# A change to a kernel

A Trainium2 kernel in raw Bass. Each change is traced through the code before it is run; then its result is given, and at the end why.

## The inputs

From the reference program:

~~~python
kernel_name = 'mk_macaron_d1_jaxref_r8_7b8864'
_drawn_inputs = setup_inputs
def setup_inputs(seed: int=0):
    np.random.seed(seed)
    _w = jnp.asarray
    def _L0_attn_setup():
        import jax, jax.numpy as jnp
        import numpy as np
        B, S, E, H, G = (2, 256, 256, 16, 4)
        D = E // H
        key = jax.random.key(seed)
        ks = jax.random.split(key, 7)
        scale = 1.0 / np.sqrt(E)
        x = jax.random.normal(ks[0], (B, S, E), dtype=jnp.float32)
        Wq = jax.random.normal(ks[1], (H, E, D), dtype=jnp.float32) * scale
        bq = jax.random.normal(ks[2], (H, D), dtype=jnp.float32) * 0.02
        Wk = jax.random.normal(ks[3], (G, E, D), dtype=jnp.float32) * scale
        bk = jax.random.normal(ks[4], (G, D), dtype=jnp.float32) * 0.02
        Wv = jax.random.normal(ks[5], (G, E, D), dtype=jnp.float32) * scale
        bv = jax.random.normal(ks[6], (G, D), dtype=jnp.float32) * 0.02
        return {'x': x, 'Wq': Wq, 'bq': bq, 'Wk': Wk, 'bk': bk, 'Wv': Wv, 'bv': bv}
    _L0_attn_in = _L0_attn_setup()
    def _L0_ffn_setup():
        import jax, jax.numpy as jnp
        import numpy as np
        H, I, E = (256, 512, 8)
        B, S = (2, 256)
        key = jax.random.key(seed)
        ks = jax.random.split(key, 5)
        scale = 0.02
        return {'hidden_states': jax.random.normal(ks[0], (B, S, H), dtype=jnp.float32), 'router_w': jax.random.normal(ks[1], (H, E), dtype=jnp.float32) * scale, 'gate_w': jax.random.normal(ks[2], (E, H, I), dtype=jnp.float32) * scale, 'up_w': jax.random.normal(ks[3], (E, H, I), dtype=jnp.float32) * scale, 'down_w': jax.random.normal(ks[4], (E, I, H), dtype=jnp.float32) * scale}
    _L0_ffn_in = _L0_ffn_setup()
    _d = {'L0_attn_x': _L0_attn_in['x'], 'L0_attn_Wq': _L0_attn_in['Wq'], 'L0_attn_bq': _L0_attn_in['bq'], 'L0_attn_Wk': _L0_attn_in['Wk'], 'L0_attn_bk': _L0_attn_in['bk'], 'L0_attn_Wv': _L0_attn_in['Wv'], 'L0_attn_bv': _L0_attn_in['bv'], 'L0_ffn_router_w': _L0_ffn_in['router_w'], 'L0_ffn_gate_w': _L0_ffn_in['gate_w'], 'L0_ffn_up_w': _L0_ffn_in['up_w'], 'L0_ffn_down_w': _L0_ffn_in['down_w']}
    _x0 = _d['L0_attn_x']
    _d['L0_attn_x'] = jax.random.normal(jax.random.fold_in(jax.random.key(seed), 1), (8, 256, 256), dtype=_x0.dtype)
    del _x0
    return _d
def setup_inputs(seed=0):
    import zlib
    import numpy as np
    out = dict(_drawn_inputs(seed))
    spreads = {}
    factors = {'L0_attn_bq': 8.0,
     'L0_attn_bk': 8.0,
     'L0_ffn_router_w': 4.376,
     'L0_ffn_gate_w': 4.08,
     'L0_ffn_up_w': 4.045,
     'L0_ffn_down_w': 4.043}
    for name, (base, spread) in spreads.items():
        noise = np.random.default_rng([zlib.crc32(name.encode()), seed]).standard_normal(out[name].shape)
        drawn = base * np.exp(spread * noise) if base else spread * noise
        out[name] = jnp.asarray(drawn.astype(out[name].dtype))
    for name, factor in factors.items():
        out[name] = (out[name] * factor).astype(out[name].dtype)
    return out
~~~

## The kernel

This version passes the check below. Parts that the changes do not touch are left out, as marked.

~~~python
from contextlib import ExitStack, nullcontext
import concourse.bass as bass
import numpy as np
from concourse import mybir
F32 = mybir.dt.float32
BF16 = mybir.dt.bfloat16
I32 = mybir.dt.int32
ALU = mybir.AluOpType
ACT = mybir.ActivationFunctionType
AX = mybir.AxisListType
P = 128
B, S, H = 8, 256, 256
T = B * S
NT = T // P
C = H // P
TB = S // P
NE, I = 8, 512
IC = I // P
NS = NT + NE - 1
WE = 3 * C * I
NH, NG, D = 16, 4, 16
# ... lines 22 to 28 left out
KROWS = len(Q_PART) * D
# ... lines 30 to 35 left out
CONST = {"ident": P, "desc": NE, "lower": NE * NE, "jrow": NS, "toks": NT * 2}
CONST_AT = dict(zip(CONST, np.cumsum([0] + list(CONST.values())[:-1]).tolist()))
CONST_N = sum(CONST.values())
CONSTB = {"identb": P, "before": P, "ones": P, "iota": P, "mask": HG * P}
CONSTB_AT = dict(zip(CONSTB, np.cumsum([0] + list(CONSTB.values())[:-1]).tolist()))
CONSTB_N = sum(CONSTB.values())
def split_partitions(a, n):
    (row, p), *cols = a.ap
    return bass.AP(a.tensor, a.offset, [[row * (p // n), n], [row, p // n], [1, int(np.prod([c for _, c in cols]))]])
def constants():
    p = np.arange(P)
    f = np.zeros((P, CONST_N), np.float32)
    b = np.zeros((P, CONSTB_N), np.float32)
    def put(a, at, name, v):
        v = np.asarray(v, np.float32).reshape(-1, np.asarray(v).shape[-1])
        a[:, at[name]:at[name] + v.shape[1]] = v
    put(f, CONST_AT, "ident", np.eye(P))
    put(f, CONST_AT, "desc", NE - np.arange(NE)[None])
    put(f, CONST_AT, "lower", (np.arange(NE)[None, :] < np.arange(NE)[:, None]).reshape(1, -1))
    put(f, CONST_AT, "jrow", np.arange(NS)[None])
    toks = np.zeros((P, NT, 2))
    toks[:, :, 0] = P * np.arange(NT)[None] - PAD
    toks[:, :, 1] = p[:, None]
    put(f, CONST_AT, "toks", toks.reshape(P, -1))
    put(b, CONSTB_AT, "identb", np.eye(P))
    put(b, CONSTB_AT, "before", p[:, None] < p[None, :])
    put(b, CONSTB_AT, "ones", np.ones((1, P)))
# ... lines 63 to 69 stand in the diff
            return ctx.enter_context(nc.sbuf_tensor(name, shape, dt))
        def sem(name):
            return ctx.enter_context(nc.semaphore(name))
        def dram(name, shape, dt=F32):
            return nc.dram_tensor(name, shape, dt).ap()
        lnrows = dram("lnrows", (T, H))
        rows = dram("rows", (T, 2 * H))
        x2d = dram("x2d", (T, H))
        ffn_out = [x2d, out]
        W = sb("W", [P, NE * WE])
        xt = sb("xt", [P, NT, H])
        xn = sb("xn", [P, 2, TB, H])
        xnT = sb("xnT", [P, 2, C, S])
        xnr = sb("xnr", [P, TB, H])
# ... lines 84 to 91 stand in the diff
        cf = sb("cf", [P, CONST_N])
        cb = sb("cb", [P, CONSTB_N], BF16)
        bn = sb("bn", [P, NT, 6])
        mv = sb("mv", [P, NT, 2])
        ve = sb("ve", [P, NT])
        hv = sb("hv", [P, NT], I32)
        rs = sb("rs", [P, NT], I32)
        nw = sb("nw", [P, NT])
        lg = sb("lg", [P, NT, NE])
        sg = sb("sg", [P, NT, NE])
        mx = sb("mx", [P, NT])
        eq = sb("eq", [P, NT, NE])
        pm = sb("pm", [P, NT])
        oh = sb("oh", [P, NT, NE], BF16)
        tot = sb("tot", [P, NE], I32)
        ntl = sb("ntl", [P, NE], I32)
        lw = sb("lw", [P, NE, NE])
        bt = sb("bt", [P, 3, NE])
        rk = sb("rk", [P, NT, NE])
        pos = sb("pos", [P, NT])
        eg = sb("eg", [1, NS, NE])
        ef = sb("ef", [1, 2, NS])
        eoff = sb("eoff", [1, NS + 1], I32)
        ip = sb("ip", [P, 3, NT], I32)
        jt = sb("jt", [P, NT])
# ... lines 117 to 122 left out
        J5 = sb("J5", [P, NT, 5, NS], BF16)
        sl = sb("sl", [P, 5, NS])
        tf = sb("tf", [P, 2, NS])
        sidx = sb("sidx", [P, NS], I32)
        gidx = sb("gidx", [P, NS], I32)
        mp2 = sb("mp2", [P, 2, NS])
        area = sb("area", [P, QB * (NH + NG) * S // 2])
        xn0 = area[:, 0:NT * H].rearrange("p (t f) -> p t f", t=NT)
        lgT = area[0:NE, NT * H:NT * H + T]
        def part(at, *shape):
            n = int(np.prod(shape))
            names = "abc"[:len(shape)]
            v = area[:, at:at + n]
            if len(shape) > 1:
                v = v.rearrange(f"p ({' '.join(names)}) -> p {' '.join(names)}",
                                **dict(zip(names, shape)))
            return v, at + n
        xg, used = part(0, XG, 2 * H)
        xT, used = part(used, 2, C, P)
        sil, used = part(used, 2, I)
        hh, used = part(used, 2, I)
        hT, used = part(used, 2, IC, P)
        ob, area_ffn = part(used, OB, H)
        q32 = sb("q32", [P, 2, S])
        qr = sb("qr", [P, 2, S])
# ... lines 148 to 153 stand in the diff
        Qs = area[:, 0:half].bitcast(BF16).rearrange("p (r h s) -> p r h s", r=QB, h=NH)
        Ks = area[:, half:].bitcast(BF16).rearrange("p (r h s) -> p r h s", r=QB, h=NG)
        V = sb("V", [P, VB, TB, NG, 2 * D])
        mxa = sb("mxa", [P, 2, TB, NH])
        nmx = sb("nmx", [P, TB, NH], BF16)
        mT = sb("mT", [NH, S], BF16)
        fin = sb("fin", [1, 2])
        PT = sb("PT", [P, 2, 3 * 512])
        OT = sb("OT", [P, 2, S])
        rc = sb("rc", [P, TB, HG])
        at = sb("at", [P, TB, HG * D])
        bank = [ctx.enter_context(nc.psum_tensor(f"bank{i}", [P, 512], F32)) for i in range(8)]
        bankm = bank[6][:, 0:P].bitcast(BF16)
        def cst(name):
            return cf[:, CONST_AT[name]:CONST_AT[name] + CONST[name]]
        def cstb(name):
            return cb[:, CONSTB_AT[name]:CONSTB_AT[name] + CONSTB[name]]
        ident, identb = cst("ident"), cstb("identb")
        rsf = rs[:].bitcast(F32)
        s_x = [sem(f"s_x{b}") for b in range(B)]
        s_cst = sem("s_cst")
        s_aw = sem("s_aw")
        s_w = [sem(f"s_w{i}") for i in range(NE // EARLY)]
        s_x2 = [sem(f"s_x2_{b}") for b in range(B)]
# ... lines 178 to 190 left out
        s_ls = [sem(f"s_ls{l}") for l in range(2)]
        s_ex = [sem(f"s_ex{l}") for l in range(2)]
        s_oh = [sem(f"s_oh{l}") for l in range(2)]
        s_rk = [sem(f"s_rk{l}") for l in range(2)]
        s_va = [sem(f"s_va{l}") for l in range(2)]
        s_jj = [sem(f"s_jj{l}") for l in range(2)]
        s_r5 = [sem(f"s_r5{l}") for l in range(2)]
        s_rj = [sem(f"s_rj{l}") for l in range(2)]
        s_sl = [sem(f"s_sl{l}") for l in range(2)]
        s_ix = [sem(f"s_ix{l}") for l in range(2)]
        f_g = [[sem(f"f_g{l}_{i}") for i in range(XG)] for l in range(2)]
        f_gx = [sem(f"f_gx{i}") for i in range(XG)]
        f_s = [[sem(f"f_s{l}_{i}") for i in range(OB)] for l in range(2)]
        f_xp = [sem(f"f_xp{l}") for l in range(2)]
        f_xs = [sem(f"f_xs{l}") for l in range(2)]
        f_gp = [sem(f"f_gp{l}") for l in range(2)]
        f_up = [sem(f"f_up{l}") for l in range(2)]
        f_si = [sem(f"f_si{l}") for l in range(2)]
        f_h = [sem(f"f_h{l}") for l in range(2)]
        f_hp = [sem(f"f_hp{l}") for l in range(2)]
        f_hs = [sem(f"f_hs{l}") for l in range(2)]
        f_y = [sem(f"f_y{l}") for l in range(2)]
        f_o = [sem(f"f_o{l}") for l in range(2)]
        a_q = sem("a_q")
        a_kv = sem("a_kv")
# ... lines 216 to 221 stand in the diff
        a_ql = sem("a_ql")
        a_qs = [sem(f"a_qs{i}") for i in range(QB)]
        a_a = sem("a_a")
        a_am = sem("a_am")
        a_nm = sem("a_nm")
        a_mp = sem("a_mp")
        a_ms = sem("a_ms")
        a_mq = [sem(f"a_mq{i}") for i in range(QB)]
        a_st = sem("a_st")
        a_e = sem("a_e")
        a_pm = sem("a_pm")
        a_o = sem("a_o")
        a_os = sem("a_os")
        a_ot = sem("a_ot")
        a_x3 = sem("a_x3")
        s_fin = [sem(f"s_fin{l}") for l in range(2)]
        block = ctx.enter_context(nc.Block())
        LN_GROUPS = (((0, 1), (1, 3), (3, 5), (5, B)), ((0, 1), (1, 4), (4, 5)))
        def tiles(k, i):
            b0, b1 = LN_GROUPS[k][i]
            return TB * b0, TB * b1
        def ln_sums(k, t, seen):
            if t % TB == 0:
                nc.vector.wait_ge((s_x, s_x2)[k][t // TB], 16)
# ... lines 246 to 362 left out
        def ln_transpose(k, b, ps):
            src = (xn0[:, TB * b:TB * b + TB], xn[:, b % 2], xnr[:])[k]
            nc.tensor.wait_ge(s_xn[k], TB * (b + 1))
            o = ps[:].rearrange("p (c s) -> p c s", c=C)
            for i in range(TB):
                for c in range(C):
                    last = nc.tensor.transpose(o[:, c, i * P:(i + 1) * P],
                                               src[:, i, c * P:(c + 1) * P], ident)
            last.then_inc(s_xp[k], 1)
        def ln_evacuate(k, b, ps):
            nc.scalar.wait_ge(s_xp[k], b + 1)
            dst = xnT[:, b % 2] if k < 2 else xnrT[:]
            nc.scalar.copy(dst, ps[:].rearrange("p (c s) -> p c s", c=C)).then_inc(s_xs[k], 1)
        def logits(b, ps):
            src = xnrT[:]
            nc.tensor.wait_ge(s_xs[2], b + 1)
            for i in range(TB):
                for c in range(C):
                    last = nc.tensor.matmul(ps[:, i * NE:(i + 1) * NE], src[:, c, i * P:(i + 1) * P],
                                            wr[:, c, :], start=(c == 0), stop=(c == C - 1))
            last.then_inc(s_lp[1], 1)
        def logits_rows(b):
# ... lines 385 to 387 left out
            for c in range(C):
                last = nc.tensor.matmul(bank[4 + b % 2][0:NE, 0:S], wr[:, c, :], xnT[:, b % 2, c, :],
                                        start=(c == 0), stop=(c == C - 1))
            last.then_inc(s_lr, 1)
        def logits_rows_copy(b):
            nc.scalar.wait_ge(s_lr, b + 1)
            nc.scalar.copy(lgT[:, S * b:S * b + S], bank[4 + b % 2][0:NE, 0:S]).then_inc(s_lt, 1)
        def logits_turn():
            nc.tensor.wait_ge(s_lt, B)
            for t in range(NT):
                last = nc.tensor.transpose(bank[4][:, t * NE:(t + 1) * NE], lgT[:, t * P:(t + 1) * P],
                                           ident[0:NE, 0:NE])
            last.then_inc(s_lp[0], 1)
        def logits_copy(b, ps):
            nc.vector.wait_ge(s_lp[1], b + 1)
            nc.vector.tensor_copy(lg[:, TB * b:TB * b + TB, :],
                                  ps[:, 0:TB * NE].rearrange("p (t e) -> p t e", e=NE)).then_inc(s_ls[1], 1)
        def rows_written(eng, l):
            eng.wait_ge(s_row[l], 16 * (l + 1) * B)
        def write_rows(eng, l, b):
            k = 2 * l
            src = xn0[:, TB * b:TB * b + TB] if k == 0 else xnr[:]
            dst = (lnrows, rows)[l][S * b:S * b + S, :].rearrange("(t p) f -> p t f", p=P)
            eng.wait_ge(s_xn[k], TB * (b + 1))
            if l == 1:
                eng.dma_start(dst[:, :, 0:H], xt[:, TB * b:TB * b + TB, :]).then_inc(s_row[l], 16)
            eng.dma_start(dst[:, :, l * H:l * H + H], src).then_inc(s_row[l], 16)
# ... lines 415 to 496 left out
        def route_act(l, i):
            t0, t1 = ROUTE_TILES[l][i]
            nc.scalar.wait_ge(s_ls[l], t1 // TB)
            nc.scalar.activation(sg[:, t0:t1], lg[:, t0:t1], ACT.Exp, scale=-1.0).then_inc(s_ex[l], 1)
        def warm(n=WARM, ps=bank[3]):
            for i in range(n):
                nc.tensor.matmul(ps[:], identb, cstb("mask"), start=True, stop=True)
# ... lines 504 to 547 left out
        def gather(l, j, k):
            if l == 0:
                gather_from(lnrows, xg[:, k % XG, H:], j, f_g[0][k % XG])
            else:
                gather_from(rows, xg[:, k % XG, :], j, f_g[1][k % XG])
        def gather_x(j, k):
            gather_from(x, xg[:, k % XG, 0:H], j, f_gx[k % XG])
# ... lines 555 to 593 left out
        def ffn_transpose(l, n):
# ... lines 595 to 598 left out
            for c in range(C):
                last = pe.transpose(bank[5][:, c * P:(c + 1) * P],
                                    xg[:, n % XG, H + c * P:H + (c + 1) * P], ident)
            last.then_inc(f_xp[l], 1)
        def ffn_transpose_hidden(l, n):
# ... lines 604 to 607 left out
            for i in range(IC):
                last = pe.transpose(bank[4][:, i * P:(i + 1) * P], hh[:, n % 2, i * P:(i + 1) * P], ident)
            last.then_inc(f_hp[l], 1)
        def ffn_gate_up(l, j, off):
# ... lines 612 to 616 left out
            for m, done in ((0, f_gp), (1, f_up)):
                for c in range(C):
                    last = pe.matmul(bank[2 * m + j % 2][:], xT[:, j % 2, c, :],
                                     W[:, bass.ds(off + (m * C + c) * I, I)],
                                     start=(c == 0), stop=(c == C - 1))
                last.then_inc(done[l], 1)
        def ffn_down(l, n, off):
# ... lines 624 to 627 left out
            for i in range(IC):
                last = pe.matmul(bank[6 + n % 2][:, 0:H], hT[:, n % 2, i, :],
                                 W[:, bass.ds(off + 2 * C * I + i * H, H)],
# ... lines 631 to 664 left out
        def ffn_act(l):
            a = nc.scalar
            def copy_hidden(n):
# ... lines 668 to 670 left out
                a.copy(hT[:, n % 2], bank[4][:].rearrange("p (i s) -> p i s", i=IC)).then_inc(f_hs[l], 1)
# ... lines 672 to 679 left out
        def ffn_dve(l):
            v = nc.vector
            def copy_tile(n):
# ... lines 683 to 685 left out
                v.tensor_copy(xT[:, n % 2], bank[5][:, 0:H].rearrange("p (c s) -> p c s", c=C)).then_inc(f_xs[l], 1)
            def finish(n):
# ... lines 688 to 691 left out
                    v.wait_ge(f_s[l][n % OB], 16 * (n // OB))
                v.scalar_tensor_tensor(out=ob[:, n % OB, :], in0=bank[6 + n % 2][:, 0:H],
                                       scalar=mp2[:, 1, n:n + 1], in1=xg[:, n % XG, 0:H],
                                       op0=ALU.mult, op1=ALU.add).then_inc(f_o[l], 1)
            def step(j):
                if j == 0:
                    copy_tile(0)
                if j + 1 < NS:
                    copy_tile(j + 1)
                v.wait_ge(f_si[l], j + 1)
                v.wait_ge(f_up[l], j + 1)
                if j >= 2:
                    v.wait_ge(f_hp[l], j - 1)
                v.tensor_tensor(hh[:, j % 2, :], sil[:, j % 2, :], bank[2 + j % 2][:], ALU.mult).then_inc(f_h[l], 1)
                if j >= 1:
                    finish(j - 1)
            ffn_steps(v, tiles_used(v, l), step, lambda j: finish(j - 1))
        def a_proj_q(b, ps=bank[7], halves=(0, 1)):
            pe = nc.tensor
            if 0 in halves:
                pe.wait_ge(s_xs[1], b + 1)
            for m in halves:
                for c in range(C):
                    last = pe.matmul(ps[:, m * S:(m + 1) * S], wq_s[:, c, m * P:(m + 1) * P],
# ... lines 716 to 735 stand in the diff
            if b >= 1:
                a.wait_ge(a_qr, 2 * b)
            for m in range(2):
                last = a.activation(q32[:, m, :], ps[:, m * S:(m + 1) * S], ACT.Identity,
                                    bias=bq_s[:, m:m + 1])
            last.then_inc(a_q32, 1)
        def a_split_act2(b):
            a = nc.scalar
            if b >= 2:
                a.wait_ge(a_qs[(b - 2) % QB], stacks_written(b - 2))
            a.wait_ge(a_q32, b + 1)
            a.copy(qp[:, b % 2, 0], q32[:]).then_inc(a_qh, 1)
            a.wait_ge(a_k32, b + 1)
            a.copy(kp[:, b % 2, 0], k32[:]).then_inc(a_qh, 1)
        def a_split_act3(b):
            a = nc.scalar
            a.wait_ge(a_qr, 2 * b + 1)
            a.copy(qp[:, b % 2, 1], qr[:]).then_inc(a_qm, 1)
            a.wait_ge(a_qr, 2 * b + 2)
            a.copy(kp[:, b % 2, 1], kr[:]).then_inc(a_qm, 1)
        def a_split_dve(b, ps=bank[6]):
            v = nc.vector
            v.wait_ge(a_kv, b + 1)
# ... lines 759 to 764 stand in the diff
                            ALU.add).then_inc(a_v, 1)
        def a_split_dve2(b, v=nc.vector):
            v.wait_ge(a_qh, 2 * b + 1)
            if b >= 1:
                v.wait_ge(a_ql, 2 * b)
            v.tensor_tensor(qr[:], q32[:], qp[:, b % 2, 0], ALU.subtract).then_inc(a_qr, 1)
            v.wait_ge(a_qh, 2 * b + 2)
            v.tensor_tensor(kr[:], k32[:], kp[:, b % 2, 0], ALU.subtract).then_inc(a_qr, 1)
        def a_split_dve3(b, v=nc.vector):
            v.wait_ge(a_qm, 2 * b + 1)
            v.tensor_tensor(qp[:, b % 2, 2], qr[:], qp[:, b % 2, 1], ALU.subtract).then_inc(a_ql, 1)
            v.wait_ge(a_qm, 2 * b + 2)
            v.tensor_tensor(kp[:, b % 2, 2], kr[:], kp[:, b % 2, 1], ALU.subtract).then_inc(a_ql, 1)
        def a_stack(sp, b, parts=range(3)):
            r = b % QB
            if b >= QB and 0 in parts:
                sp.wait_ge(a_st, 3 * NG * (b - QB + 1))
                sp.dma_start(Qs[KROWS:KROWS + 1, r], zrow.rearrange("o (h s) -> o h s", h=NH)).then_inc(a_qs[r], 16)
            for part in parts:
                ready = (a_qh, a_qm, a_ql)[part]
                sp.wait_ge(ready, 2 * b + 1)
                third = qp[:, b % 2, part].rearrange("p m s -> p (m s)")
                for k in [k for k, q in enumerate(Q_PART) if q == part]:
                    sp.dma_start(Qs[k * D:k * D + D, r].rearrange("d h s -> d (h s)"),
# ... lines 789 to 791 left out
                for k in [k for k, q in enumerate(K_PART) if q == part]:
                    sp.dma_start(Ks[k * D:k * D + D, r].rearrange("d g s -> d (g s)"), third).then_inc(a_qs[r], 16)
# ... lines 794 to 800 left out
        def a_max_pe(m, u):
# ... lines 802 to 815 left out
            else:
                for h in range(2):
                    pe.matmul(o[:, h * S:(h + 1) * S], Qs[:, r, HG * g + 2 * (u - 1) + h, P:S],
                              Ks[:, r, g, :], start=(h == 0), stop=False)
                last = pe.matmul(o[:].rearrange("p (h k) -> p h k", h=2)[:, :, P:S], identb,
# ... lines 821 to 842 left out
        def a_neg_pe(b):
            pe = nc.tensor
            pe.wait_ge(a_nm, b + 1)
            for i in range(TB):
                last = pe.transpose(bankm[0:NH, i * P:(i + 1) * P], nmx[:, i, :], identb)
            last.then_inc(a_mp, 1)
        def a_neg_copy(b):
            v = nc.vector
            v.wait_ge(a_mp, b + 1)
            if b >= 1:
                v.wait_ge(a_mq[(b - 1) % QB], 16 * ((b - 1) // QB + 1))
            v.tensor_copy(mT[:], bankm[0:NH, 0:S]).then_inc(a_ms, 1)
        def a_scores(n, u):
# ... lines 856 to 866 left out
            else:
                rhs = Qs[:, r, HG * g:HG * g + HG, P:S]
# ... lines 869 to 871 left out
        def a_exp(n, u):
# ... lines 873 to 876 left out
            a.activation(PT[:, n % 2, u * 512:(u + 1) * 512], bank[u][:], ACT.Exp,
                         scale=D ** -0.5).then_inc(a_e, 1)
# ... lines 879 to 885 left out
        def a_values(n):
# ... lines 887 to 889 left out
            pe.wait_ge(a_v, b + 1)
            if n >= 1:
                pe.wait_ge(a_os, n)
            c0 = (n % 2) * S
            for h in range(HG):
                pe.matmul(bank[5][32 * h:32 * h + 32, c0:c0 + S], V[:, b % VB, 0, g, :],
                          PT[:, n % 2, h * S:(h + 1) * S], start=True, stop=False, tile_position=(0, 32 * h))
            for h in range(HG):
                last = pe.matmul(bank[5][32 * h:32 * h + 32, c0 + P:c0 + S], V[:, b % VB, 1, g, :],
# ... lines 899 to 901 left out
        def a_values_copy(n):
# ... lines 903 to 906 left out
            a.copy(OT[:, n % 2, :], bank[5][:, (n % 2) * S:(n % 2) * S + S]).then_inc(a_os, 1)
        def a_heads_pe(n):
# ... lines 909 to 912 left out
            for i in range(TB):
                last = pe.transpose(bank[7][:, i * P:(i + 1) * P], OT[:, n % 2, i * P:(i + 1) * P], ident)
            last.then_inc(a_ot, 1)
        heads = bank[7][:, 0:S].rearrange("p (t h d) -> p t h d", t=TB, h=HG)
        def a_heads_sum(n, seen):
            nc.vector.wait_ge(a_ot, n + 1)
            mark(nc.vector.reciprocal(rc[:], heads[:, :, :, D]), seen)
        def a_heads_div(n, seen):
            nc.vector.wait_ge(dve, seen[0])
            mark(nc.vector.tensor_tensor(at[:].rearrange("p t (h d) -> p t h d", h=HG), heads[:, :, :, 0:D],
                                         rc[:].unsqueeze(3).to_broadcast([P, TB, HG, D]), ALU.mult), seen)
        def a_heads_add(n, seen):
            b, g = divmod(n, NG)
            nc.vector.wait_ge(dve, seen[0])
            xs = xt[:, TB * b:TB * b + TB, HG * D * g:HG * D * (g + 1)]
            nc.vector.tensor_tensor(xs, xs, at[:], ALU.add).then_inc(a_x3, 1)
        PRO_T = (bank[6], bank[0], bank[6], bank[6])
        PRO_Q = (bank[7], bank[1], bank[7])
        PRO_KV = (bank[5], bank[2], bank[5])
        @block.sync
        def _(sp):
            for b in range(B):
                sp.dma_start(xt[:, TB * b:TB * b + TB, :],
                             x[S * b:S * b + S, :].rearrange("(t p) f -> p t f", p=P)).then_inc(s_x[b], 16)
            def load_expert(e):
                w = W[:, e * WE:(e + 1) * WE]
                for m, src in enumerate((gate[e], up[e])):
                    sp.dma_start(w[:, m * C * I:(m + 1) * C * I].rearrange("p (c n) -> p c n", c=C),
                                 src.rearrange("(c p) n -> p c n", p=P)).then_inc(s_w[e // EARLY], 16)
                sp.dma_start(w[:, 2 * C * I:].rearrange("p (i n) -> p i n", i=IC),
                             down[e].rearrange("(i p) n -> p i n", p=P)).then_inc(s_w[e // EARLY], 16)
            load_expert(0)
            for b in range(B):
                write_rows(sp, 0, b)
            for e in range(1, EARLY):
                load_expert(e)
            for e in range(EARLY, NE):
# ... lines 950 to 957 stand in the diff
            rows_written(sp, 0)
            for b in range(B):
                sp.dma_start(xt[:, TB * b:TB * b + TB, :],
                             x2d[S * b:S * b + S, :].rearrange("(t p) f -> p t f", p=P)).then_inc(s_x2[b], 16)
            a_stack(sp, 0)
            a_stack(sp, 1)
            a_stack(sp, 2, (0, 1))
            a_max_row(sp, 0)
            a_stack(sp, 2, (2,))
            for b in range(B):
                if b + 1 < B:
                    a_max_row(sp, b + 1)
                if b + 3 < B:
                    a_stack(sp, b + 3)
        @block.gpsimd
        def _(p):
            seen = [0]
            nc.gpsimd.memset(V[:], 0.0).then_inc(s_const, 1)
            p.wait_ge(s_const, 1)
            nc.gpsimd.memset(V[:, :, :, :, D:D + 1], 1.0).then_inc(s_const, 1)
            p.wait_ge(s_const, 2)
            for i in range(1, len(LN_GROUPS[0]) - 1):
                ln_newton(0, i, seen)
            p.wait_ge(s_rs[0], len(LN_GROUPS[0]) - 1)
# ... lines 982 to 997 left out
                if n + 1 < NG * B:
                    a_mask(n + 1)
                b, g = divmod(n, NG)
                if g < TB and b + 4 < B:
                    ln_apply(1, b + 4, p, (g,))
                if g == 2 and b + 3 < B:
                    a_split_dve3(b + 3, p)
                if g == 3:
                    round_newton(b, seen)
            ffn_pool(1)
        @block.scalar
        def _(a):
            for dst, src in ((cf[:], constf), (wr[:], router.rearrange("(c p) e -> p c e", p=P)),
                             (cb[:], constb)):
                a.dma_start(dst, src).then_inc(s_cst, 16)
            for b in range(B):
                if b >= 2:
                    a.wait_ge(s_lr, b - 1)
                ln_evacuate(0, b, bank[6 + b % 2])
                if b >= 1:
                    logits_rows_copy(b - 1)
            logits_rows_copy(B - 1)
            route_act(0, 0)
            ffn_act(0)
# ... lines 1022 to 1027 stand in the diff
            for u in range(3):
                a_exp(0, u)
            for n in range(NG * B):
                b, g = divmod(n, NG)
                more = n + 1 < NG * B
                prep = b + 3 < B
                if more:
                    a_exp(n + 1, 0)
                if prep and g == 1:
                    a_split_act2(b + 3)
                if prep and g == 2:
                    a_split_act3(b + 3)
                if more:
                    a_exp(n + 1, 1)
                    a_exp(n + 1, 2)
                if g == 2 and b >= 2:
                    ln_evacuate(2, b - 2, bank[6])
                    write_rows(a, 1, b - 2)
# ... lines 1046 to 1051 stand in the diff
            write_rows(a, 1, B - 2)
            route_act(1, 0)
            ln_evacuate(2, B - 1, bank[6])
            write_rows(a, 1, B - 1)
            route_act(1, 1)
            ffn_act(1)
        @block.vector
        def _(v):
            seen = [0]
            for t in range(*tiles(0, 0)):
                ln_sums(0, t, seen)
            ln_stats(0, 0, seen)
            ln_newton(0, 0, seen, v)
            for i in range(1, len(LN_GROUPS[0]) + 1):
                if i < len(LN_GROUPS[0]):
                    ln_stats(0, i, seen)
                if i == len(LN_GROUPS[0]) - 1:
                    ln_newton(0, i, seen, v)
                else:
                    for b in range(*LN_GROUPS[0][i - 1]):
                        ln_apply(0, b)
                if i + 1 < len(LN_GROUPS[0]):
                    for t in range(*tiles(0, i + 1)):
                        ln_sums(0, t, seen)
            v.wait_ge(s_lp[0], 1)
            v.tensor_copy(lg[:], bank[4][:, 0:NT * NE].rearrange("p (t e) -> p t e", e=NE)).then_inc(s_ls[0], B)
# ... lines 1078 to 1084 left out
            ln_newton(1, 0, seen, v)
            ln_apply(1, 0)
            ln_stats(1, 1, seen)
            v.wait_ge(s_const, 4)
            for t in range(*tiles(1, 2)):
                ln_sums(1, t, seen)
            ln_apply(1, 1)
            a_split_dve(0, PRO_KV[0])
            a_split_dve2(0)
            a_split_dve3(0)
            ln_stats(1, 2, seen)
            a_split_dve(1, PRO_KV[1])
            for m in range(NG + 3):
                for u in range(3):
                    a_max_dve(m, u)
                if m == 1:
                    ln_apply(1, 3)
                if m == 2:
                    a_split_dve(2, PRO_KV[2])
                if m == 3:
                    a_neg_dve(0)
                    a_neg_copy(0)
            for n in range(NG * B):
                b, g = divmod(n, NG)
                m = n + NG + 3
                more = m < NG * B
                prep = b + 3 < B
                if g == 1 and prep:
                    a_split_dve(b + 3)
                if n >= 2:
                    a_heads_sum(n - 2, seen)
                if more:
                    a_max_dve(m, 0)
                if n >= 2:
                    a_heads_div(n - 2, seen)
                if g == 2 and b >= 1:
                    round_stats_done(b, seen)
                if g == 1 and b + 1 < B:
                    a_neg_copy(b + 1)
                if g == 3 and b >= 2:
                    logits_copy(b - 2, bank[6])
                if n >= 2:
                    a_heads_add(n - 2, seen)
                if more:
                    a_max_dve(m, 1)
                if g == 2:
                    round_aggr(b, seen)
                if g == 1 and prep:
                    a_split_dve2(b + 3)
                if g == 2:
                    round_eps(b, seen)
                if more:
                    a_max_dve(m, 2)
                if g == 2:
                    round_half(b, seen)
                if g == 0 and b + 1 < B:
                    a_neg_dve(b + 1)
                if g == 0 and b + 5 < B:
                    round_stats_next(b, seen)
                if g == 0 and b >= 2:
                    ln_apply(2, b - 2)
                if g == 2:
                    round_guess(b, seen)
            for n in (NG * B - 2, NG * B - 1):
                if n == NG * B - 1:
                    ln_apply(2, B - 2)
                a_heads_sum(n, seen)
                a_heads_div(n, seen)
                a_heads_add(n, seen)
            round_stats_done(B, seen)
            round_aggr(B, seen)
            round_eps(B, seen)
            round_half(B, seen)
            round_guess(B, seen)
            round_newton(B, seen)
            logits_copy(B - 2, bank[6])
            ln_apply(2, B - 1)
            route_choice(1, 0, seen)
            logits_copy(B - 1, bank[6])
            route_choice(1, 1, seen)
            route_dve(1, seen)
            ffn_dve(1)
        @block.tensor
        def _(pe):
            pe.wait_ge(s_cst, 16 * 3)
            pe.wait_ge(s_st[0], 1)
            warm()
            for b in range(B):
                if b >= 2:
                    pe.wait_ge(s_xs[0], b - 1)
                ln_transpose(0, b, bank[6 + b % 2])
                if b >= 1:
                    logits_rows(b - 1)
            logits_rows(B - 1)
            logits_turn()
            pe.wait_ge(s_ls[0], B)
# ... lines 1181 to 1194 stand in the diff
                    a_max_pe(m, u)
                    if 2 <= m <= NG + 1:
                        warm(1, bank[0])
                    if (m, u) == (0, 1):
                        ln_transpose(1, 2, PRO_T[2])
                    if (m, u) == (0, 2):
                        pe.wait_ge(a_q32, 1)
                        pe.wait_ge(a_v, 1)
                        pe.wait_ge(a_k32, 1)
                        a_proj_q(2, PRO_Q[2], (0,))
# ... lines 1205 to 1213 stand in the diff
                if m == NG - 1:
                    pe.wait_ge(s_xs[1], 4)
                    a_neg_pe(0)
                if m == NG + 1:
                    for u in range(3):
                        a_scores(0, u)
            for n in range(NG * B):
                b, g = divmod(n, NG)
# ... lines 1222 to 1227 stand in the diff
                    a_scores(n + 1, 1)
                if g == 1:
                    if b >= 3:
                        pe.wait_ge(s_ls[1], b - 2)
                    pe.wait_ge(a_v, min(b + 4, B))
                    pe.wait_ge(a_k32, min(b + 4, B))
                    if b + 1 < B:
                        a_neg_pe(b + 1)
                if g == 2 and b >= 2:
                    pe.wait_ge(a_ms, min(b + 2, B))
                    if b >= 3:
                        pe.wait_ge(s_ls[1], b - 2)
                    ln_transpose(2, b - 2, bank[6])
                if g == 3 and b >= 2:
                    logits(b - 2, bank[6])
                if m < NG * B:
                    a_max_pe(m, 1)
                if n + 1 < NG * B:
                    a_scores(n + 1, 2)
                a_values(n)
                if m < NG * B:
                    a_max_pe(m, 2)
                if g == 0 and b + 3 < B:
                    if n >= 2:
                        pe.wait_ge(a_x3, n - 1)
                    a_proj_q(b + 3)
                    a_proj_kv(b + 3)
                if g == 0 and b == B - 3:
                    pe.wait_ge(s_ls[1], b - 2)
                    warm(5, bank[6])
                if n >= 1:
                    pe.wait_ge(a_q32, min(b + 4, B))
                    a_heads_pe(n - 1)
                if g == 3 and b + 4 < B:
                    pe.wait_ge(a_ms, b + 2)
                    if b >= 2:
                        pe.wait_ge(s_ls[1], b - 1)
                    ln_transpose(1, b + 4, bank[6])
            a_heads_pe(NG * B - 1)
            pe.wait_ge(s_ls[1], B - 2)
            ln_transpose(2, B - 2, bank[6])
            logits(B - 2, bank[6])
            pe.wait_ge(s_ls[1], B - 1)
            ln_transpose(2, B - 1, bank[6])
            logits(B - 1, bank[6])
            pe.wait_ge(s_ls[1], B)
            route_pe(1)
            ffn_pe(1)
def kernel(**inputs):
    import concourse.bacc as bacc
    from concourse.bass_utils import run_bass_kernel_spmd
# ... lines 1279 to 1294 stand in the diff
        "constf": cf, "constb": cbf.astype(ml_dtypes.bfloat16),
        "zrow": np.zeros((1, NH * S), ml_dtypes.bfloat16),
    }
    nc = bacc.Bacc("TRN2", target_bir_lowering=False, num_devices=1)
    args = [nc.dram_tensor(n, v.shape, mybir.dt.from_np(v.dtype), kind="ExternalInput").ap()
            for n, v in arrays.items()]
    out = nc.dram_tensor("out", (T, H), F32, kind="ExternalOutput").ap()
    macaron(nc, *args, out)
    r = run_bass_kernel_spmd(nc, [arrays], core_ids=[0])
    return r.results[0]["out"].reshape(B, S, H)
~~~

## The check

Each version is built for the chip and then run in the instruction-level simulator with its race detector on. The run must end, and the outputs must be finite and agree with the reference within bounds. A version can fail by a data race, a semaphore race, a deadlock, NaN or inf, wrong values, a read of memory that it has not written, or a refusal by the build. The simulator fills memory that was never written with NaN and refuses most reads of bytes that still belong to an earlier tile.

## Change 1, to the kernel above

~~~diff
--- before.py
+++ after.py
@@ -63,7 +63,7 @@
     put(b, CONSTB_AT, "iota", p[None, :])
     put(b, CONSTB_AT, "mask", np.tile(np.where(p[None, :] > p[:, None], NEG, 0.0), (1, HG)))
     return f, b
-def macaron(nc, x, wq, bq, wk, bk, wv, bv, router, gate, up, down, constf, constb, zrow,
+def macaron(nc, x, wq, bq, wkv, bk, bv, router, gate, up, down, constf, constb, zrow,
             out):
     with ExitStack() as ctx:
         def sb(name, shape, dt=F32):
@@ -84,8 +84,7 @@
         xnrT = sb("xnrT", [P, C, S])
         wr = sb("wr", [P, C, NE])
         wq_s = sb("wq_s", [P, C, NH * D])
-        wk_s = sb("wk_s", [P, C, NG * D])
-        wv_s = sb("wv_s", [P, C, NG * D])
+        wkv_s = sb("wkv_s", [P, C, 2 * NG * D])
         bq_s = sb("bq_s", [P, 2])
         bk_s = sb("bk_s", [NG * D, 1])
         bv_s = sb("bv_s", [P, NG * D])
@@ -148,6 +147,7 @@
         qp = sb("qp", [P, 2, 3, 2, S], BF16)
         k32 = sb("k32", [NG * D, S])
         kr = sb("kr", [NG * D, S])
+        vT = sb("vT", [P, S])
         kp = J5[0:NG * D].rearrange("p t k j -> p (t k j)")[:, 0:2 * 3 * S].rearrange(
             "p (r k s) -> p r k s", r=2, k=3)
         half = QB * NH * S // 2
@@ -216,6 +216,8 @@
         a_q32 = sem("a_q32")
         a_k32 = sem("a_k32")
         a_v = sem("a_v")
+        a_vt = sem("a_vt")
+        a_vp = sem("a_vp")
         a_qh = sem("a_qh")
         a_qr = sem("a_qr")
         a_qm = sem("a_qm")
@@ -716,20 +718,23 @@
                                      xnT[:, b % 2, c, :], start=(c == 0), stop=(c == C - 1))
             if 1 in halves:
                 last.then_inc(a_q, 1)
-        def a_proj_k(b, ps=bank[6]):
+        def a_proj_kv(b, ps=bank[6]):
             for c in range(C):
-                nc.tensor.matmul(ps[0:NG * D, 0:S], wk_s[:, c, :], xnT[:, b % 2, c, :],
-                                 start=(c == 0), stop=(c == C - 1))
-        def a_proj_v(b, ps=bank[6]):
+                last = nc.tensor.matmul(ps[:, 0:S], wkv_s[:, c, :], xnT[:, b % 2, c, :],
+                                        start=(c == 0), stop=(c == C - 1))
+            last.then_inc(a_kv, 1)
+        def a_vt_act(b, ps=bank[6]):
+            a = nc.scalar
+            a.wait_ge(a_kv, b + 1)
+            if b >= 1:
+                a.wait_ge(a_vp, b)
+            a.copy(vT[NG * D:P], ps[NG * D:P, 0:S]).then_inc(a_vt, 1)
+        def a_vt_pe(b, ps=bank[6]):
+            nc.tensor.wait_ge(a_vt, b + 1)
             for i in range(TB):
-                for c in range(C):
-                    last = nc.tensor.matmul(ps[:, S + i * NG * D:S + (i + 1) * NG * D],
-                                            xnT[:, b % 2, c, i * P:(i + 1) * P], wv_s[:, c, :],
-                                            start=(c == 0), stop=(c == C - 1))
-            last.then_inc(a_kv, 1)
-        def a_proj_kv(b, ps=bank[6]):
-            a_proj_k(b, ps)
-            a_proj_v(b, ps)
+                last = nc.tensor.transpose(ps[:, S + i * NG * D:S + (i + 1) * NG * D],
+                                           vT[NG * D:P, i * P:(i + 1) * P], ident[NG * D:P, NG * D:P])
+            last.then_inc(a_vp, 1)
         def a_split_act(b, ps=bank[7]):
             a = nc.scalar
             a.wait_ge(a_q, b + 1)
@@ -759,6 +764,7 @@
             if b >= 1:
                 v.wait_ge(a_qr, 2 * b)
             v.tensor_scalar(k32[:], ps[0:NG * D, 0:S], bk_s[:], None, ALU.add).then_inc(a_k32, 1)
+            v.wait_ge(a_vp, b + 1)
             v.tensor_tensor(V[:, b % VB, :, :, 0:D],
                             ps[:, S:S + TB * NG * D].rearrange("p (t g d) -> p t g d", t=TB, g=NG),
                             bv_s[:].rearrange("p (g d) -> p g d", g=NG).unsqueeze(1).to_broadcast([P, TB, NG, D]),
@@ -950,8 +956,7 @@
                 sp.wait_ge(s_pace, 2 * (e - EARLY) + 1)
                 load_expert(e)
             for dst, src in ((wq_s[:], wq.rearrange("(c p) e -> p c e", p=P)),
-                             (wk_s[:], wk.rearrange("(c p) e -> p c e", p=P)),
-                             (wv_s[:], wv.rearrange("(c p) e -> p c e", p=P)),
+                             (wkv_s[:], wkv.rearrange("(c p) e -> p c e", p=P)),
                              (bq_s[:], bq), (bk_s[:], bk), (bv_s[:], bv)):
                 sp.dma_start(dst, src).then_inc(s_aw, 16)
             sp.wait_ge(s_fin[0], 1)
@@ -1022,6 +1027,7 @@
             for b in range(3):
                 ln_evacuate(1, b, PRO_T[b])
                 a_split_act(b, PRO_Q[b])
+                a_vt_act(b, PRO_KV[b])
                 a_split_act2(b)
                 a_split_act3(b)
             ln_evacuate(1, 3, PRO_T[3])
@@ -1046,6 +1052,7 @@
                 a_values_copy(n)
                 if prep and g == 0:
                     a_split_act(b + 3)
+                    a_vt_act(b + 3)
                 if g == 3 and b + 4 < B:
                     ln_evacuate(1, b + 4, bank[6])
             ln_evacuate(2, B - 2, bank[6])
@@ -1181,14 +1188,18 @@
             route_pe(0)
             pe.wait_ge(s_w[0], 48 * EARLY)
             ffn_pe(0)
-            pe.wait_ge(s_aw, 16 * 6)
+            pe.wait_ge(s_aw, 16 * 5)
             pe.wait_ge(s_fin[0], 1)
             pe.wait_ge(s_st[1], 1)
             warm()
-            for b in range(2):
-                ln_transpose(1, b, PRO_T[b])
-                a_proj_q(b, PRO_Q[b])
-                a_proj_kv(b, PRO_KV[b])
+            ln_transpose(1, 0, PRO_T[0])
+            a_proj_q(0, PRO_Q[0])
+            a_proj_kv(0, PRO_KV[0])
+            ln_transpose(1, 1, PRO_T[1])
+            a_vt_pe(0, PRO_KV[0])
+            a_proj_q(1, PRO_Q[1])
+            a_proj_kv(1, PRO_KV[1])
+            a_vt_pe(1, PRO_KV[1])
             pe.wait_ge(s_const, 5)
             for m in range(NG + 3):
                 for u in range(3):
@@ -1205,9 +1216,9 @@
                     if (m, u) == (1, 0):
                         a_proj_q(2, PRO_Q[2], (1,))
                     if (m, u) == (1, 1):
-                        a_proj_k(2, PRO_KV[2])
-                    if (m, u) == (1, 2):
-                        a_proj_v(2, PRO_KV[2])
+                        a_proj_kv(2, PRO_KV[2])
+                    if (m, u) == (2, 0):
+                        a_vt_pe(2, PRO_KV[2])
                     if (m, u) == (2, 1):
                         pe.wait_ge(s_xs[1], 3)
                         ln_transpose(1, 3, PRO_T[3])
@@ -1222,6 +1233,8 @@
                 m = n + NG + 3
                 if n + 1 < NG * B:
                     a_scores(n + 1, 0)
+                if g == 1 and b + 3 < B:
+                    a_vt_pe(b + 3)
                 if m < NG * B:
                     a_max_pe(m, 0)
                 if n + 1 < NG * B:
@@ -1279,16 +1292,15 @@
     a = {k: np.asarray(v) for k, v in inputs.items()}
     cf, cbf = constants()
     import ml_dtypes
-    by_head = lambda w: np.ascontiguousarray(w.transpose(1, 0, 2).reshape(H, -1))
     wq = a["L0_attn_Wq"].reshape(NH // 2, 2, H, D).transpose(2, 1, 3, 0).reshape(H, -1)
     bq = a["L0_attn_bq"].reshape(NH // 2, 2, D).transpose(1, 2, 0).reshape(2, P)
     arrays = {
         "x": a["L0_attn_x"].reshape(T, H),
         "wq": np.ascontiguousarray(wq),
         "bq": np.ascontiguousarray(bq.T),
-        "wk": np.ascontiguousarray(a["L0_attn_Wk"].transpose(1, 2, 0).reshape(H, -1)),
+        "wkv": np.concatenate([a["L0_attn_Wk"].transpose(1, 2, 0).reshape(H, -1),
+                               a["L0_attn_Wv"].transpose(1, 0, 2).reshape(H, -1)], 1),
         "bk": np.ascontiguousarray(a["L0_attn_bk"].T).reshape(NG * D, 1),
-        "wv": by_head(a["L0_attn_Wv"]),
         "bv": np.ascontiguousarray(np.broadcast_to(a["L0_attn_bv"].reshape(1, -1), (P, NG * D))),
         "router": a["L0_ffn_router_w"], "gate": a["L0_ffn_gate_w"],
         "up": a["L0_ffn_up_w"], "down": a["L0_ffn_down_w"],
~~~

### Trace

1. Hunks in order.
   - Signature: `wk, wv` become `wkv`.
   - SBUF: `wk_s` and `wv_s` become `wkv_s` [P, C, 128].
   - New `vT` [P, S] fp32 and semaphores `a_vt`, `a_vp`.
   - `a_proj_kv` is one C-step group into `ps[:, 0:S]`, then `a_kv`. `a_vt_act` (ScalarE) copies `ps[64:128, 0:S]` to `vT[64:128]`. `a_vt_pe` transposes into `ps[:, S:S+128]`.
   - `a_split_dve`: a wait on `a_vp` before the V add.
   - Sync: five weight DMAs instead of six.
   - Scalar: `a_vt_act` in the prologue and at g == 0.
   - Tensor: wait 16*5; prologue reordered; `a_proj_kv(2)` at (1,1), `a_vt_pe(2)` at (2,0), `a_vt_pe(b+3)` at g == 1.
   - Host: `wkv` concatenated.

2. Host layout. Does each half keep its meaning? Wk gives columns in (d, g) order as before. Wv uses `transpose(1, 0, 2)`, the same order as `by_head`. K lands on partitions 0-63 and V on 64-127. The transpose of `vT[64:128, i*128:...]` is [128 tokens, 64 (g d)], written at `S + i*64`; the DVE reads `(t g d)` there. The values agree. `setup_inputs` supplies both weights.

3. Space and load count. `wkv_s` has C*128 floats, equal to the two 64-column buffers it replaces. `vT` adds 1 KiB per partition; the total cannot be formed from the printed lines. DMAs on `s_aw`: wq, wkv, bq, bk, bv, so 5*16 = 80 matches `16 * 5`.

4. Operand legality. The ScalarE copy has input and output both starting at partition 64. The transpose has data and identity both starting at partition 64 (K = 64), with output on 128 partitions and 64 columns. The bias add reads partitions 0-63. The V add has one PSUM input. All are fp32. `ident[64:128, 64:128]` is an identity block. Nothing here is refused by a stated rule.

5. Reuse of `vT`. ScalarE writes batch b after `a.wait_ge(a_vp, b)`, and `a_vp` rises once per batch on the last transpose. b = 0 needs no wait, b = 1 waits for 1, b = 7 waits for 7. PE reads after `a_vt >= b+1`. The unwritten lower half of `vT` is never read.

6. Deadlock, b = 0. DVE runs `ln_apply(1, 1)` before `a_split_dve(0)`, so PE's `ln_transpose(1, 1)`, placed before `a_vt_pe(0)`, can get its rows. ScalarE reaches `a_vt_act(0)` after `a_split_act(0)`, which needs only `a_q`. PE then raises `a_vp` to 1, and DVE continues.
   b = 1: ScalarE gets through `a_split_act3(0)` because DVE issues `a_split_dve2(0)` before `a_split_dve(1)`. PE's `a_vt_pe(1)` follows.

7. Deadlock, b = 2 and the loop. `a_vt_pe(2)` at (2,0) needs ScalarE through `a_split_act(2)`, hence `a_qr >= 4`. The subtraction for b = 1 is not on the printed vector list and is presumably among the left-out Pool lines; it needs `a_k32 >= 2`, given before the DVE max loop. No printed wait makes it depend on PE at (2,0).
   Loop, n = 0: projections of batch 3 end PE's g = 0 iteration, ScalarE makes `a_vt` = 4 at the end of its own, and PE waits for it at n = 1 after `a_scores(2, 0)`. DVE waits for `a_vp` = 4 at n = 1. The last, b = 4, produces batch 7. No cycle appears.

8. PSUM bank, first pair. After `a_kv`, ScalarE reads partitions 64-127 and DVE reads 0-63 of the same bank at once. The Trainium skill's PSUM page states collisions per bank and 32-partition quadrant, and 0-63 and 64-127 share no quadrant. That pair is harmless.

9. PSUM bank, second pair. What orders DVE's `v.tensor_scalar(k32[:], ps[0:NG * D, 0:S], ...)` against PE's transposes into `ps[:, S + ...]`? The transposes write all 128 partitions, so quadrants 0 and 1 of the same bank are shared, at other columns. `a_vt_pe` has a single wait: `nc.tensor.wait_ge(a_vt, b + 1)`. `a_vt` comes from ScalarE, whose waits in `a_vt_act` are `a_kv >= b+1` and `a_vp >= b`. Neither follows `a_k32` of batch b. Formerly every PE write of this pair came before `a_kv`, so DVE's reads followed them all.

10. Could an order come indirectly? For b = 0, ScalarE waits for `a_k32 >= 1` only in `a_split_act2(0)`, which it issues after `a_vt_act(0)`. PE's preceding `ln_transpose(1, 1)` waits on `s_xn[1]`, raised by `ln_apply(1, 1)`, which precedes the k32 read on DVE. So once `a_vt` is 1, PE may write bank 5 while DVE reads it.
    For b = 2, DVE issues k32 after `a_max_dve(2, 2)`, while PE transposes into bank 5 just after issuing `a_max_pe(2, 0)`; nothing printed joins them.
    In the loop at n = 1, `pe.wait_ge(a_k32, min(b + 4, B))` stands after `a_vt_pe(3)`, so it comes too late for bank 6. The wait `v.wait_ge(a_vp, b + 1)` comes after the k32 read and orders only the V add.

11. Does sharing only the bank matter? The PSUM page says a TensorE write against a VectorE read in one bank and quadrant collides even at disjoint columns, with wrong data read. The kernel's own `a_values` waits `a_os, n` before writing the other half of bank 5, which is bank-level care absent here.

12. Row tiles. The 64-row transposes follow the full-row projections in the same bank, but `a_vt` implies `a_kv`, so those are complete. `a_neg_pe` on bank 6 waits for `a_v` first. No second conflict comes from this.

13. Weighing. Values, counts and progress hold. The one fault is the unordered PE write beside DVE's k32 read in one bank and quadrants, first possible at b = 0 in bank 5, then every batch. It depends on being treated at bank granularity, since the columns are disjoint. The forecast is a data race reported as a PSUM bank conflict.

Verdict before the run: it fails with a data race (chance of passing: 20 in 100).

### Result

The version failed with a data race.

~~~text
PsumBankConflict: PSUM bank conflict (core 0): PE WRITE(bank5) and the earlier DVE READ(bank5) both use PSUM bank 5, partitions 0-31, and nothing orders them: the earlier instruction is DVE instruction #221 and engine PE is only synchronized with DVE instructions through #220.
Prior Instruction I-3031 : DVE TensorScalarPtr wait:S[a_kv]>=1 out=[dt.float32@k32_set:[[256, 64], [1, 256]]] in=[dt.float32@bank5_set:[[512, 64], [1, 256]], dt.float32@bk_s_set:[[1, 64], [1, 1]]] op0=AluOpType.add reverse0=False op1=AluOpType.bypass reverse1=False apply_transpose=False is_tensor_scalar_addr=False is_scalar_tensor_tensor=False is_tensor_tensor_scan=False negate_second_output=False  update:S[a_k32]++1
Current Instruction I-6549 :  PE Matmult wait:S[a_vt]>=1 out=[dt.float32@bank5_set+256:[[512, 128], [1, 64]]] in=[dt.float32@cf_set+16384:[[255, 64], [1, 64]], dt.float32@vT_set+16384:[[256, 64], [1, 128]]] start_tensor_calc=True stop_tensor_calc=True is_transpose=True tile_size=(64, 128) tile_position=(64, 0) 
~~~

## Trying a fix

Steps 9 and 10 found this: the read is the `k32` add (#221, bank 5, partitions 0-31), the write `a_vt_pe(0)`'s transpose, ordered only through #220. It must wait for `a_k32`; batch 2's call must also follow `a_max_pe(2, 2)`, since DVE's `k32` follows `a_max_dve(2, 2)`.

~~~diff
--- before.py
+++ after.py
@@ -732,4 +732,5 @@
         def a_vt_pe(b, ps=bank[6]):
             nc.tensor.wait_ge(a_vt, b + 1)
+            nc.tensor.wait_ge(a_k32, b + 1)
             for i in range(TB):
                 last = nc.tensor.transpose(ps[:, S + i * NG * D:S + (i + 1) * NG * D],
@@ -1218,5 +1219,5 @@
                     if (m, u) == (1, 1):
                         a_proj_kv(2, PRO_KV[2])
-                    if (m, u) == (2, 0):
+                    if (m, u) == (2, 2):
                         a_vt_pe(2, PRO_KV[2])
                     if (m, u) == (2, 1):
~~~

The wait in `a_vt_pe` covers every batch and bank. `a_k32` rises before DVE waits for `a_vp`, so the two waits form no cycle. Moving batch 2's transposes to (2, 2) keeps the maxima that DVE needs ahead of the wait. In the loop, DVE adds `k32` before `a_max_dve(m, 0)`, so the existing place serves. The main risks are waits in left-out lines and a second fault that the first hid. Chance of passing: 86 in 100.

The patched version passed the check.

The run confirms the order from the `k32` read to the transposes, though not on a chip. The patch cures the fault and gives up their overlap. The "must" for batch 2 rests on the left-out body of `a_max_dve`; no run tried the new wait with the call left at (2, 0). `a.wait_ge(a_k32, b + 1)` in `a_vt_act` would order the pair too, at the cost of ScalarE's overlap with the read; it would need the same place for batch 2's call, if `a_max_dve` waits for `a_max_pe` as the try takes it to.

## Why change 1 failed

The deciding rule is the Trainium skill's PSUM page: a TensorE write and a VectorE read in one bank and 32-partition quadrant at the same time collide even at disjoint columns, raising `PSUM_COLLISION` with wrong read data. Before the change every PE write of K and V came ahead of `a_kv`, for which DVE waits. A chip whose accesses overlap in time would be harmed; whether they would overlap is not run.

The trace in hindsight. The forecast was right, by the right cause. Steps 9 and 10 decided it, and step 8's harmless pair is consistent with the quadrant rule.

Step 7 rested on left-out Pool lines for the b = 1 subtraction ("presumably"), and step 3 left the space total open. The build reached the simulator, so space and operand legality held.

The failing run does not settle the deadlock question for later batches. The patched version ran to its end with right values, but with batch 2's transposes at (2, 2) and one more wait. It supports the values, the counts and the reuse of `vT`; the progress of the version as first changed, with those transposes at (2, 0), remains not run.

To carry over. When a change adds a TensorE write into a PSUM bank that another engine already reads, check that the write is ordered, before or after, against every read of that bank and quadrant by another engine, not only the read that supplies its operand, even at disjoint columns.
